# A change to a kernel

A Trainium2 kernel in raw Bass. Each change is traced through the code before it is run; then its result is given, and at the end why.

## The inputs

From the reference program:

~~~python
kernel_name = 'mk_decoder_preln_d1_seqx_r8_3d35d0'
~~~

The reference program's inputs, by name, type and shape:

~~~text
x: float32 [64, 128, 128]
ctx_1024: float32 [64, 120, 128]
mask_Bx1xS2x1_bk0: bool [64, 1, 120, 1]
L0_attn_W_DQ: float32 [128, 32]
L0_attn_W_UQ: float32 [32, 128]
L0_attn_W_QR: float32 [32, 64]
L0_attn_W_DKV: float32 [128, 32]
L0_attn_W_UK: float32 [32, 128]
L0_attn_W_UV: float32 [32, 128]
L0_attn_W_KR: float32 [128, 4]
L0_attn_W_O: float32 [128, 128]
L0_xattn_q1W: float32 [128, 128]
L0_xattn_w1W: float32 [128, 128]
L0_xattn_o1W: float32 [128, 128]
L0_xattn_q2W: float32 [128, 128]
L0_xattn_w2W: float32 [128, 128]
L0_xattn_o2W: float32 [128, 128]
L0_xattn_ffW1: float32 [128, 512]
L0_xattn_ffb1: float32 [512]
L0_xattn_ffW2: float32 [512, 128]
L0_xattn_ffb2: float32 [128]
L0_xattn_g1: float32 [128]
L0_xattn_b1: float32 [128]
L0_xattn_g2: float32 [128]
L0_xattn_b2: float32 [128]
L0_xattn_g3: float32 [128]
L0_xattn_b3: float32 [128]
L0_ffn_router_w: float32 [16, 128]
L0_ffn_router_b: float32 [16]
L0_ffn_expert_w: float32 [16, 128, 128]
~~~

## The kernel

This version passes the check below. Parts that the changes do not touch are left out, as marked.

~~~python
import math
from contextlib import ExitStack
import numpy as np
import concourse.bass as bass
from concourse import mybir
F32 = mybir.dt.float32
F16 = mybir.dt.float16
BF16 = mybir.dt.bfloat16
U8 = mybir.dt.uint8
ALU = mybir.AluOpType
ACT = mybir.ActivationFunctionType
AX = mybir.AxisListType.X
B, S, D = 64, 128, 128
SC = 120
H, DH, DR, DL = 16, 8, 4, 32
FF = 4 * D
E, TOPK = 16, 6
NJ, NG = 4, H // 4
QW = 4
NQ = B // QW
# ... lines 21 to 27 stand in the diff
MQ, MK, MV, MR = 0, H * DH, 2 * H * DH, 3 * H * DH
MEND = MR + H * DR + DR
ROWS_MLA = 2 * (DH + DR)
MLA, SA, CA = 0, 1, 2
LEAD = 16
class Signal:
    def __init__(self, sem, base=0):
        self.sem, self.base = sem, LEAD + base
    def at(self, n):
        return self.base + n
def apart(eng):
    eng.nop(nofuse=True)
def decoder_kernel(nc, a, out):
    ctx = ExitStack()
    with ctx:
        def sb(name, shape, dt=F32):
            return ctx.enter_context(nc.sbuf_tensor(name, shape, dt))
# ... lines 45 to 48 left out
        X = sb("X", [128, B, D])
        Y = sb("Y", [128, B, D])
        T = sb("T", [128, B, 128])
        L = sb("L", [128, B, E])
        id32 = sb("id32", [128, 128])
        id16 = sb("id16", [128, 128], F16)
        idb = sb("idb", [128, 128], BF16)
        cosT = sb("cosT", [128, DR])
        nsin = sb("nsin", [128, DR // 2])
        psin = sb("psin", [128, DR // 2])
# ... lines 59 to 65 stand in the diff
        w_uq = sb("w_uq", [DL, H * DH + H * DR])
        w_ukv = sb("w_ukv", [DL, 2 * H * DH])
        w_mla = sb("w_mla", [128, MEND])
        w_raw = sb("w_raw", [128, 4, D])
        w_x1 = sb("w_x1", [128, 2, D])
        w_x2 = sb("w_x2", [128, 2, D])
        w_o = sb("w_o", [128, 3, D])
# ... lines 73 to 76 left out
        gb = sb("gb", [128, 6, D])
# ... lines 78 to 88 left out
        st6 = sb("st6", [128, 2, 6])
        mv = sb("mv", [128, 2, 2])
        veps = sb("veps", [128, 2])
        rstd = sb("rstd", [128, 2])
        xn = sb("xn", [128, 2, D])
        cx = sb("cx", [SC, 2, D])
        xnT = sb("xnT", [128, 2, 256])
# ... lines 96 to 99 left out
        QK = sb("QK", [128, 2, 3, H, 32], F16)
        QKT = sb("QKT", [128, 2, 3, NG, 128], F16)
        V = sb("V", [128, 2, H, 32])
        negm = sb("negm", [128, 2, NJ, 32], BF16)
        mT = sb("mT", [128, 2, 128], BF16)
        nmr = sb("nmr", [128, 2, SC], BF16)
        P = sb("P", [128, 2, NJ, NG, 128])
        OT = sb("OT", [128, 2, NG * 128])
        rden = sb("rden", [128, 2, H])
        O = sb("O", [128, 2, D])
        OTT = sb("OTT", [128, 2, 128])
        st6c = sb("st6c", [128, 2, 6])
        mvc = sb("mvc", [128, 2, 2])
        vepsc = sb("vepsc", [128, 2])
        rstdc = sb("rstdc", [128, 2])
        r0 = sb("r0", [128, 2, D])
        r1 = sb("r1", [128, 2, D])
        r2 = sb("r2", [128, 2, D])
        SS = ps("SS", [128, NJ, NG, 128])
        B0 = ps("B0", [128, 512])
        B1 = ps("B1", [128, 2, NG, 128], F16)
        B2 = ps("B2", [128, 512])
# ... lines 122 to 127 stand in the diff
        s_init, s_small = sem("init_done"), sem("small_transposed")
        s_wt, s_wtc, s_wf, s_wfc = (sem(n) for n in
                                    ("wd_transposed", "wd_copied", "wf_product", "wf_copied"))
        s_mr, s_prep2, s_prep = sem("mask_terms"), sem("later_weights_ready"), sem("weights_ready")
        per_batch = {
# ... lines 133 to 139 stand in the diff
            "took": (1, 1, 1), "statsc": (0, 1, 1), "aggrc": (0, 1, 1), "vepsc": (0, 1, 1),
            "rstdc": (0, 1, 1), "nrm": (0, 1, 1), "gain": (0, 1, 1), "done": (0, 1, 1)}
        attn_sem = {n: sem(f"attn_{n}") for n in per_batch}
        sems = [{n: Signal(attn_sem[n], B * sum(c[:k])) for n, c in per_batch.items()} for k in range(3)]
        s_ctx = [sem("ctx_loaded0"), sem("ctx_loaded1")]
        NW2 = 4 + 2 + 4 + 6 + 3
        block = ctx.enter_context(nc.Block())
        def pe_step(pe, p, norm, proj, soft, vals, outp):
            q = 1 - p
# ... lines 149 to 154 stand in the diff
                for u in range(2):
                    for g in range(NG):
                        for j in (2 * u, 2 * u + 1):
                            if k == MLA:
                                r = slice(32 * j, 32 * j + ROWS_MLA)
                                pe.matmul(SS[:, j, g, :], QKT[r, p, 1, g, :], QKT[r, p, 0, g, :],
                                          start=True, stop=False)
                                mm = pe.matmul(SS[:, j, g, :], QKT[r, p, 2, g, :], QKT[r, p, 0, g, :],
                                               start=False, stop=True)
                            else:
                                r = slice(32 * j, 32 * j + 32)
                                pe.matmul(SS[0:nk, j, g, :], sel[32 * j:32 * j + NG, g, 0:nk],
                                          mT[32 * j:32 * j + NG, p, :], start=True, stop=False)
# ... lines 168 to 197 stand in the diff
                pe.transpose(B3[:, 0:128], xn[:, q, :], id32[:]).then_inc(m["xnT_ps"].sem, 1)
# ... lines 199 to 221 stand in the diff
                pe.wait_ge(m["xnT"].sem, m["xnT"].at(s + 2))
                pe.wait_ge(m["lo"].sem, m["lo"].at(s + 1))
                if k == MLA:
                    pe.matmul(B0[:, 0:MEND], xnT[:, q, 0:128], w_mla[:], start=True, stop=True
                              ).then_inc(m["proj"].sem, 1)
                elif k == SA:
                    pe.matmul(B0[:, 0:256], xnT[:, q, 0:128], w_x1[:].rearrange("p a n -> p (a n)"),
                              start=True, stop=True).then_inc(m["proj"].sem, 1)
                else:
# ... lines 231 to 251 stand in the diff
                pe.wait_ge(m["lo"].sem, m["lo"].at(s + 2))
                if outp:
                    pe.wait_ge(sems[outp[0]]["took"].sem, sems[outp[0]]["took"].at(outp[1] - 1))
                for t in range(2):
                    n = 128 if t == 0 else nk
                    for g in range(NG):
                        mm = pe.transpose(B1[:, t, g, 0:n],
                                          QK[0:n, q, t, 4 * g:4 * g + 4, :].rearrange("t h r -> t (h r)"),
                                          id16[0:n, 0:n])
                mm.then_inc(m["qkT_ps"].sem, 1)
# ... lines 262 to 282 stand in the diff
                m, nk = sems[k], SC if k == CA else S
                act.wait_ge(m["ST"].sem, m["ST"].at(2 * s + u + 1))
                act.wait_ge(m["PV"].sem, m["PV"].at(s - 1))
                o = P[0:nk, p, 2 * u:2 * u + 2].rearrange("k j g q -> k (j g q)")
                src = SS[0:nk, 2 * u:2 * u + 2].rearrange("k j g q -> k (j g q)")
                if k == CA:
                    apart(act)
                    act.activation(o, src, ACT.Exp, bias=maskbias[:, bass.ds(s, 1)], scale=SCALE_X
                                   ).then_inc(m["exp"].sem, 1)
# ... lines 292 to 299 stand in the diff
                act.wait_ge(m["xnT_ps"].sem, m["xnT_ps"].at(s + 2))
# ... lines 301 to 319 stand in the diff
                                   B0[:, 0:MV].rearrange("t (a h d) -> t a h d", a=2, d=DH),
                                   ACT.Copy).then_inc(m["hi"].sem, 1)
                    act.activation(V[:, q, :, 0:DH], B0[:, MV:MR].rearrange("t (h d) -> t h d", d=DH),
                                   ACT.Copy).then_inc(m["v"].sem, 1)
                else:
                    qv = B0[:, 0:128].rearrange("t (h o d) -> t h o d", o=1, d=DH).broadcast_to([128, H, 2, DH])
                    act.activation(QK[:, q, 0, :, 0:2 * DH].rearrange("t h (r d) -> t h r d", r=2), qv,
                                   ACT.Copy).then_inc(m["hi"].sem, 1)
                    if k == CA:
                        act.wait_ge(m["lo"].sem, m["lo"].at(s))
# ... lines 330 to 332 left out
                    act.activation(V[0:nk, q, :, 0:DH], B0[0:nk, 128:256].rearrange("t (h d) -> t h d", d=DH),
                                   ACT.Copy).then_inc(m["v"].sem, 1)
                    if k == CA:
                        act.wait_ge(m["kf"].sem, m["kf"].at(s + 2))
                        src = kf[0:nk, q, :]
                    else:
                        src = B0[0:nk, 128:256]
# ... lines 340 to 354 stand in the diff
                m = sems[MLA]
                v.wait_ge(m["exp"].sem, m["exp"].at(2 * s + u + 1))
                for j in (2 * u, 2 * u + 1):
                    ins = v.scalar_tensor_tensor(P[:, p, j], P[:, p, j], P_LO,
# ... lines 359 to 364 stand in the diff
                for u in range(2):
                    v.wait_ge(m["S"].sem, m["S"].at(2 * s + u + 1))
                    v.wait_ge(m["mT_ps"].sem, m["mT_ps"].at(s - 1))
                    v.tensor_reduce(negm[:, p, 2 * u:2 * u + 2, 0:NG], SS[:, 2 * u:2 * u + 2, :, 0:nk],
                                    AX, ALU.max, negate=True).then_inc(m["max"].sem, 1)
            if outp:
                k, s = outp
                m, i = sems[k], s - 2
                v.wait_ge(m["wo"].sem, m["wo"].at(s - 1))
                if k == MLA:
                    v.tensor_tensor(X[:, i, :], B1f[:, 0:128], X[:, i, :], ALU.add).then_inc(m["took"].sem, 1)
                else:
                    v.wait_ge(m["nrm"].sem, m["nrm"].at(s - 3))
# ... lines 378 to 422 stand in the diff
                v.wait_ge(m["hi"].sem, m["hi"].at((1 if k == MLA else 2) * (s + 2)))
                v.wait_ge(m["v"].sem, m["v"].at(s + 2))
                if k == MLA:
                    x = B0[:, MR:MEND].rearrange("t (h d) -> t h d", d=DR)
                    x2 = B0[:, MR:MEND].rearrange("t (h c e) -> t h c e", e=2, c=DR // 2)
                    y2 = rt2[:, q].rearrange("t h (c e) -> t h c e", e=2)
                    n = [128, H + 1, DR // 2]
# ... lines 430 to 432 left out
                    v.tensor_tensor(y2[:, :, :, 1], x2[:, :, :, 0], psin[:].unsqueeze(1).broadcast_to(n),
                                    ALU.mult).then_inc(m["t1"].sem, 1)
# ... lines 435 to 438 left out
                    v.wait_ge(m["lo"].sem, m["lo"].at(s))
                    v.tensor_tensor(rr[:, q], rt1[:, q], rt2[:, q], ALU.add).then_inc(m["rot"].sem, 1)
# ... lines 441 to 444 left out
                    v.tensor_copy(QK[:, q, 1, :, DH:DH + DR], kr).then_inc(m["rhi"].sem, 1)
# ... lines 446 to 448 left out
                    v.tensor_tensor(QK[:, q, 1, :, 2 * DH + DR:ROWS_MLA], kr, QK[:, q, 1, :, DH:DH + DR],
                                    ALU.subtract).then_inc(m["lo"].sem, 1)
                else:
                    ksrc = kf[0:nk, q, :] if k == CA else B0[0:nk, 128:256]
                    bc = lambda z, n: z.rearrange("t (h o d) -> t h o d", o=1, d=DH).broadcast_to([n, H, 2, DH])
                    v.tensor_tensor(QK[:, q, 0, :, 2 * DH:32].rearrange("t h (r d) -> t h r d", r=2),
                                    bc(B0[:, 0:128], 128),
                                    QK[:, q, 0, :, 0:2 * DH].rearrange("t h (r d) -> t h r d", r=2),
                                    ALU.subtract)
# ... lines 458 to 510 stand in the diff
                v.wait_ge(m["rstd"].sem, m["rstd"].at(s + 3))
                v.wait_ge(m["xnT_ps"].sem, m["xnT_ps"].at(s + 1))
                if k == SA:
# ... lines 514 to 524 stand in the diff
                k, s = norm
                m = sems[k]
                if isinstance(s, int):
                    po.wait_ge(sems[SA]["done"].sem, sems[SA]["done"].at(s + 3))
# ... lines 529 to 543 stand in the diff
                po.wait_ge(m["aggrc"].sem, m["aggrc"].at(s - 1))
                po.wait_ge(m["rstdc"].sem, m["rstdc"].at(s - 3))
                apart(po)
                po.tensor_scalar(vepsc[:, p:p + 1], mvc[:, p, 1:2], LN_EPS, None, ALU.add
                                 ).then_inc(m["vepsc"].sem, 1)
                po.wait_ge(m["vepsc"].sem, m["vepsc"].at(s - 1))
                po.wait_ge(m["nrm"].sem, m["nrm"].at(s - 3))
                po.tensor_tensor(rstdc[:, p:p + 1], vepsc[:, p:p + 1], neghalf[:, 1:2], ALU.pow
                                 ).then_inc(m["rstdc"].sem, 1)
            if norm and norm[0] != CA:
                k, s = norm
                m = sems[k]
                po.wait_ge(m["aggr"].sem, m["aggr"].at(s + 3))
                po.wait_ge(m["rstd"].sem, m["rstd"].at(s + 1))
                apart(po)
                po.tensor_scalar(veps[:, p:p + 1], mv[:, p, 1:2], LN_EPS, None, ALU.add).then_inc(m["veps"].sem, 1)
                po.wait_ge(m["veps"].sem, m["veps"].at(s + 3))
                po.wait_ge(m["xn"].sem, m["xn"].at(s + 1))
                po.tensor_tensor(rstd[:, p:p + 1], veps[:, p:p + 1], neghalf[:, 1:2], ALU.pow
                                 ).then_inc(m["rstd"].sem, 1)
            if norm and norm[0] == SA:
                k, s = norm
                m = sems[k]
                po.wait_ge(m["xn"].sem, m["xn"].at(s + 3))
                apart(po)
                po.tensor_copy(Y[:, s + 2, :], xn[:, p, :]).then_inc(m["nm"].sem, 1)
            if norm and norm[0] == CA:
                k, s = norm
                m = sems[k]
                po.wait_ge(m["S"].sem, m["S"].at(2 * (s + 1)))
                apart(po)
                po.tensor_copy(nmr[:, p, :], mask_terms[:, s + 2, :]).then_inc(m["nm"].sem, 1)
# ... lines 576 to 601 left out
        NHC = FF // 128
# ... lines 603 to 616 left out
        def mlp_pool_step(po, s, p, runs):
            q = 1 - p
            if runs(1):
                po.wait_ge(f["yT_ps"].sem, f["yT_ps"].at(s))
                po.tensor_copy(yb[:, q], Y[:, bass.ds(QW * (s + 1), QW), :]).then_inc(f["y"].sem, 1)
            if runs(-1):
                for ag, ve, rs in (("ag", "ve", "rs"), ("ag2", "ve2", "rs2")):
                    po.wait_ge(f[ag].sem, f[ag].at(s))
                    apart(po)
                    po.tensor_scalar(ve4[:], mv8[:, :, 1], LN_EPS, None, ALU.add).then_inc(f[ve].sem, 1)
# ... lines 627 to 629 left out
        def mlp_pe_step(pe, s, p, runs):
            q = 1 - p
            if runs(1):
# ... lines 633 to 635 left out
                for b in range(QW):
                    mm = pe.transpose(B0[:, b * 128:(b + 1) * 128], yb[:, q, b, :], id32[:])
                mm.then_inc(f["yT_ps"].sem, 1)
            if runs(-1):
                pe.wait_ge(f["o"].sem, f["o"].at(s))
                pe.wait_ge(f["r"].sem, f["r"].at(s - 1))
                for b in range(QW):
                    mm = pe.transpose(B3[:, b * 128:(b + 1) * 128], oT[:, q, b * 128:(b + 1) * 128], id32[:])
                mm.then_inc(f["b_ps"].sem, 1)
# ... lines 645 to 650 left out
            if runs(-2):
                pe.wait_ge(f["n2"].sem, f["n2"].at(s - 1))
                pe.wait_ge(f["t"].sem, f["t"].at(s - 2))
                for b in range(QW):
                    mm = pe.transpose(B1f[:, b * 128:(b + 1) * 128], t2[:, b, :], id32[:])
                mm.then_inc(f["t_ps"].sem, 1)
            if runs(0):
                pe.wait_ge(f["o"].sem, f["o"].at(s))
                for c in range(NHC):
                    pe.wait_ge(f["h"].sem, f["h"].at(NHC * s + c + 1))
                    mm = pe.matmul(B2[:], w_f2[:, c, :], hT[:, p, c, :], start=(c == 0), stop=(c == NHC - 1))
                mm.then_inc(f["o_ps"].sem, 1)
            if runs(-2):
# ... lines 664 to 668 left out
                for b in range(QW):
                    mm = pe.matmul(B0[:, b * E:(b + 1) * E], tT[:, p, b * 128:(b + 1) * 128], w_r[:],
# ... lines 671 to 768 left out
        def moe_gates(v, s, p):
# ... lines 770 to 794 left out
            v.tensor_scalar(g6[:, :, 1], g6[:, :, 0], MOE_EPS, None, ALU.add).then_inc(e["s6e"].sem, 1)
            v.wait_ge(e["s6e"].sem, e["s6e"].at(s + 1))
            v.reciprocal(g6[:, :, 2], g6[:, :, 1]).then_inc(e["r6"].sem, 1)
            v.wait_ge(e["r6"].sem, e["r6"].at(s + 1))
            v.tensor_tensor(gsel[:], graw[:], bc(g6[:, :, 2]), ALU.mult).then_inc(e["g1"].sem, 1)
            v.wait_ge(e["g1"].sem, e["g1"].at(s + 1))
            v.tensor_reduce(g6[:, :, 3], gsel[:], AX, ALU.add).then_inc(e["ga"].sem, 1)
# ... lines 802 to 805 left out
            v.reciprocal(g6[:, :, 1], g6[:, :, 0]).then_inc(e["gr"].sem, 1)
            v.wait_ge(e["gr"].sem, e["gr"].at(s + 1))
            v.wait_ge(e["sc"].sem, e["sc"].at(QW * (s - 1)))
            v.tensor_tensor(gate[:, p], gsel[:], bc(g6[:, :, 1]), ALU.mult).then_inc(e["gate"].sem, 1)
# ... lines 810 to 842 left out
        def moe_pool_step(po, s, p, runs):
# ... lines 844 to 848 left out
            if runs(0):
                for b in range(QW):
# ... lines 851 to 853 left out
                    po.tensor_tensor(padd[:, b2], sc[:, b2, 0:4], sc[:, b2, 4:8], ALU.add).then_inc(e["p1"].sem, 1)
# ... lines 855 to 859 left out
                    po.tensor_tensor(psum3[:, b2], padd[:, b2, 0], padd[:, b2, 1], ALU.add).then_inc(e["p3"].sem, 1)
        def moe_dve_step(v, s, p, runs):
            if runs(1):
                moe_logits(v, s + 1)
            if runs(0):
                v.wait_ge(e["gate"].sem, e["gate"].at(s + 1))
                for b in range(QW):
# ... lines 867 to 869 left out
                    for x in range(ND):
                        src = bank(b2, x // 4)[:, x % 4 * D:(x % 4 + 1) * D]
# ... lines 872 to 883 left out
                    v.scalar_tensor_tensor(ob[:, b2, :], acc[:, b2, (ND - 1) % 2, :], epsT[:, p, b:b + 1],
                                           psum3[:, b2], ALU.add, ALU.add).then_inc(e["out"].sem, 1)
            elif runs(1):
                moe_gates(v, s + 1, 1 - p)
        def moe_store(sp):
# ... lines 889 to 893 left out
            for b2 in range(2):
                sp.wait_ge(e_st[b2], 16 * (B // 2))
        @block.vector
        def _(v):
            v.memset(QK[:].rearrange("p a t h r -> p (a t h r)").bitcast(F32), 0.0)
            v.memset(V[:], 0.0).then_inc(s_init, 1)
# ... lines 900 to 906 stand in the diff
            v.tensor_copy(id16[:], id32[:])
            v.tensor_copy(idb[:], id32[:])
            v.tensor_copy(sel[:], sel32[:].unsqueeze(2).broadcast_to([128, NG, 128])).then_inc(s_init, 1)
            v.wait_ge(s_wt, 1)
            v.tensor_copy(w_dT[:, 0, :], B0[0:DL, 0:128])
# ... lines 912 to 915 left out
            v.tensor_copy(w_mla[:, MK:MR], B3[:, 0:256]).then_inc(s_prep, 1)
# ... lines 917 to 932 left out
            for k in (SA, CA):
                seam(v, dve_step, k)
                if k == SA:
                    v.wait_ge(sems[MLA]["took"].sem, sems[MLA]["took"].at(B))
                steady(v, dve_step, k)
            seam(v, dve_step, CA + 1)
            v.wait_ge(sems[CA]["done"].sem, sems[CA]["done"].at(B))
# ... lines 940 to 942 left out
        def warm_up(pe, k):
            pe.wait_ge(sems[k]["lo"].sem, sems[k]["lo"].at(3))
# ... lines 945 to 947 left out
        def _(pe):
# ... lines 949 to 951 left out
            pe.transpose(B0[0:DL, 128:256], w_dqkv[:, DL:2 * DL], id32[:]).then_inc(s_wt, 1)
            pe.wait_ge(s_wtc, 1)
            pe.matmul(B2[:, 0:192], w_dT[:, 0, :], w_uq[:], start=True, stop=True)
            pe.matmul(B3[:, 0:256], w_dT[:, 1, :], w_ukv[:], start=True, stop=True).then_inc(s_wf, 1)
# ... lines 956 to 960 left out
            pe.wait_ge(sems[MLA]["lo"].sem, sems[MLA]["lo"].at(B - 1))
            pe.transpose(B0[0:SC, 320:320 + B], mask_f[:], id32[0:B, 0:B])
            pe.transpose(B0[:, 256:256 + E], w_rt[:], id32[0:E, 0:E]).then_inc(s_small, 1)
# ... lines 964 to 969 left out
            pe.wait_ge(sems[CA]["done"].sem, sems[CA]["done"].at(B))
# ... lines 971 to 974 left out
        def _(act):
# ... lines 976 to 979 left out
            for k in (SA, CA):
                seam(act, act_step, k)
                if k == SA:
                    act.activation(mask_terms[:].rearrange("p b t -> p (b t)"),
                                   mask_rows[:].rearrange("p b t -> p (b t)"),
                                   ACT.Copy, scale=MASKED).then_inc(s_mr, 1)
                steady(act, act_step, k)
            seam(act, act_step, CA + 1)
            act.wait_ge(sems[CA]["done"].sem, sems[CA]["done"].at(B))
# ... lines 989 to 992 left out
        def _(po):
# ... lines 994 to 1004 left out
            po.wait_ge(sems[CA]["done"].sem, sems[CA]["done"].at(B))
# ... lines 1006 to 1084 left out
~~~

## The check

Each version is built for the chip and then run in the instruction-level simulator with its race detector on. The run must end, and the outputs must be finite and agree with the reference within bounds. A version can fail by a data race, a semaphore race, a deadlock, NaN or inf, wrong values, a read of memory that it has not written, or a refusal by the build. The simulator fills memory that was never written with NaN and refuses most reads of bytes that still belong to an earlier tile. The race detector takes semaphore waits and drains, with what follows from them, as order. Queue order serves between TensorE's matmuls and transposes, except in the row-tile case below; on another engine it does not order a compute instruction's write after an earlier compute instruction's read, whatever the distance. It also counts as data races, when nothing orders them, two engines on one PSUM bank and 32-partition quadrant, reads included; two matmuls from different row tiles of one tiling mode into one bank and quadrant; and two Pool instructions in which different Q7 cores both read or both write the same 16 partitions, the cores being counted from each operand's start partition. A wait on an engine's compute instruction covers its earlier compute instructions. Most reads of SBUF or PSUM bytes last written under another tensor's name are refused, padding included.

## Change 1, to the kernel above

~~~diff
--- before.py
+++ after.py
@@ -21,7 +21,7 @@
 LN_EPS = 1e-5
 MOE_EPS = 1e-10
 CLIP = 80.0
-MASKED = -1e9
+MASKED = -998244352.0
 SCALE_MLA = 1.0 / math.sqrt(DH + DR)
 SCALE_X = 1.0 / math.sqrt(DH)
 P_LO = math.exp(-CLIP * SCALE_MLA)
@@ -59,7 +59,7 @@
         causal = sb("causal", [128, 128])
         sel32 = sb("sel32", [128, NG])
         sel = sb("sel", [128, NG, 128], BF16)
-        onesb = sb("onesb", [128, 128], BF16)
+        mean = sb("mean", [128, 128], BF16)
         neghalf = sb("neghalf", [128, 4])
         w_dqkv = sb("w_dqkv", [128, 2 * DL])
         w_dT = sb("w_dT", [DL, 2, 128])
@@ -122,6 +122,7 @@
         B3 = ps("B3", [128, 512])
         B1f = B1[:].rearrange("r t g k -> r (t g k)").bitcast(F32)
         B3b = B3[:, 256:320].bitcast(BF16)
+        B3k = B3[:, 128:384].bitcast(F16)
         s_x0, s_x1 = sem("x_first"), sem("x_rest")
         s_c, s_w, s_w2, s_m = (sem(n) for n in
                                ("consts_loaded", "mla_weights_loaded", "weights_loaded", "mask_loaded"))
@@ -133,7 +134,7 @@
             "stats": (1, 1, 0), "aggr": (1, 1, 0), "veps": (1, 1, 0), "rstd": (1, 1, 0), "xn": (1, 1, 1),
             "xnT_ps": (1, 1, 1), "xnT": (1, 1, 1), "proj": (1, 1, 1), "v": (1, 1, 1), "kf": (0, 0, 1),
             "hi": (1, 2, 2), "lo": (1, 1, 1), "t1": (1, 0, 0), "rot": (1, 0, 0), "rhi": (1, 0, 0),
-            "kb": (1, 0, 0), "qkT_ps": (2, 1, 1), "qkT_ps2": (1, 0, 0), "qkT": (1, 1, 1), "nm": (0, 1, 1),
+            "kb": (1, 0, 0), "kbT_ps": (1, 0, 0), "kbT": (1, 0, 0), "qkT_ps": (1, 1, 1), "qkT": (1, 1, 1), "nm": (0, 1, 1),
             "S": (0, 2, 2), "max": (0, 2, 2), "mT_ps": (0, 1, 1), "mT": (0, 1, 1), "ST": (2, 2, 2),
             "exp": (2, 2, 2), "clip": (2, 0, 0), "PV": (1, 1, 1), "OT": (1, 1, 1), "OTt": (1, 1, 1),
             "rden": (1, 1, 1), "O": (1, 1, 1), "O_ps": (1, 1, 1), "OTT": (1, 1, 1), "wo": (1, 1, 1),
@@ -149,6 +150,7 @@
             def score_pass(k, s, m, nk):
                 if k == MLA:
                     pe.wait_ge(m["qkT"].sem, m["qkT"].at(s + 1))
+                    pe.wait_ge(m["kbT"].sem, m["kbT"].at(s + 1))
                     pe.wait_ge(m["exp"].sem, m["exp"].at(2 * s))
                 else:
                     pe.wait_ge(m["mT"].sem, m["mT"].at(s + 1))
@@ -168,30 +170,18 @@
                                 mm = pe.matmul(SS[0:nk, j, g, :], QKT[r, p, 1, g, 0:nk], QKT[r, p, 0, g, :],
                                                start=False, stop=True)
                     mm.then_inc(m["ST"].sem, 1)
-            if soft and soft[0] != MLA:
-                k, s = soft
-                m, nk = sems[k], SC if k == CA else S
-                pe.wait_ge(m["qkT"].sem, m["qkT"].at(s + 1))
-                if k == CA:
-                    pe.wait_ge(m["nm"].sem, m["nm"].at(s + 1))
-                pe.wait_ge(m["exp"].sem, m["exp"].at(2 * s))
-                for u in range(2):
-                    for g in range(NG):
-                        for j in (2 * u, 2 * u + 1):
-                            r = slice(32 * j, 32 * j + 32)
-                            if k == CA:
-                                pe.matmul(SS[:, j, g, 0:nk], onesb[32 * j:32 * j + 1, :],
-                                          nmr[32 * j:32 * j + 1, p, :], start=True, stop=False)
-                            mm = pe.matmul(SS[:, j, g, 0:nk], QKT[r, p, 0, g, :], QKT[r, p, 1, g, 0:nk],
-                                           start=(k != CA), stop=True)
-                    mm.then_inc(m["S"].sem, 1)
-            if soft and soft[0] == MLA:
-                score_pass(*soft, sems[MLA], S)
             if proj:
                 k, s = proj
                 m, nk = sems[k], SC if k == CA else S
                 pe.wait_ge(m["xn"].sem, m["xn"].at(s + 2))
-                pe.wait_ge(m["OTT"].sem, m["OTT"].at(s - 1))
+                pe.wait_ge(m["xnT"].sem, m["xnT"].at(s + 1))
+                if k == MLA:
+                    pe.wait_ge(m["kbT"].sem, m["kbT"].at(s + 1))
+                if k == SA and isinstance(s, int):
+                    pe.wait_ge(sems[MLA]["kbT"].sem, sems[MLA]["kbT"].at(B))
+                if k != MLA:
+                    pe.wait_ge(m["mT"].sem, m["mT"].at(s))
+                pe.wait_ge(m["OTT"].sem, m["OTT"].at(s - 2))
                 if k == CA:
                     pe.wait_ge(s_ctx[q], 8 * (s + 1 - q) + 16)
                     pe.transpose(B3[:, 128:128 + nk], cx[:, q, :], id32[0:nk, 0:nk])
@@ -199,23 +189,35 @@
             if outp:
                 k, s = outp
                 m = sems[k]
-                pe.wait_ge(m["OTT"].sem, m["OTT"].at(s - 1))
-                pe.wait_ge(m["qkT"].sem, m["qkT"].at(s + 1 if proj or soft else B))
-                pe.matmul(B1f[:, 0:128], OTT[:, p, :], w_o[:, k, :], start=True, stop=True
-                          ).then_inc(m["wo"].sem, 1)
-            if vals:
-                k, s = vals
+                pe.wait_ge(m["O"].sem, m["O"].at(s - 1))
+                if not proj:
+                    pe.wait_ge(m["OTT"].sem, m["OTT"].at(s - 2))
+                    pe.wait_ge(m["mT"].sem, m["mT"].at(B if not soft else s))
+                    pe.wait_ge(m["xnT"].sem, m["xnT"].at(B))
+                pe.transpose(B3[:, 384:512], O[:, p, :], id32[:]).then_inc(m["O_ps"].sem, 1)
+            if soft and soft[0] != MLA:
+                k, s = soft
                 m, nk = sems[k], SC if k == CA else S
-                pe.wait_ge(m["v"].sem, m["v"].at(s))
-                pe.wait_ge(m["O"].sem, m["O"].at(s - 1))
+                pe.wait_ge(m["qkT"].sem, m["qkT"].at(s + 1))
+                if k == SA and isinstance(s, int):
+                    pe.wait_ge(sems[MLA]["exp"].sem, sems[MLA]["exp"].at(2 * B))
+                if k == CA:
+                    pe.wait_ge(m["nm"].sem, m["nm"].at(s + 1))
                 for u in range(2):
-                    pe.wait_ge((m["clip"] if k == MLA else m["exp"]).sem, (m["clip"] if k == MLA else m["exp"]).at(2 * s + u - 1))
+                    pe.wait_ge(m["exp"].sem, m["exp"].at(2 * s + u - 1))
+                    if k == CA:
+                        for j in (2 * u, 2 * u + 1):
+                            pe.matmul(SS[:, j, :, 0:nk], mean[:],
+                                      nmr[:, p, :].unsqueeze(1).broadcast_to([128, NG, nk]),
+                                      start=True, stop=False)
                     for g in range(NG):
                         for j in (2 * u, 2 * u + 1):
-                            mm = pe.matmul(B2[32 * j:32 * j + 32, g * 128:(g + 1) * 128],
-                                           V[0:nk, q, 4 * g + j, :], P[0:nk, q, j, g, :],
-                                           start=True, stop=True)
-                mm.then_inc(m["PV"].sem, 1)
+                            r = slice(32 * j, 32 * j + 32)
+                            mm = pe.matmul(SS[:, j, g, 0:nk], QKT[r, p, 0, g, :], QKT[r, p, 1, g, 0:nk],
+                                           start=(k != CA), stop=True)
+                    mm.then_inc(m["S"].sem, 1)
+            if soft and soft[0] == MLA:
+                score_pass(*soft, sems[MLA], S)
             if proj:
                 k, s = proj
                 m, nk = sems[k], SC if k == CA else S
@@ -231,21 +233,36 @@
                     pe.matmul(B0[:, 0:128], xnT[:, q, 0:128], w_x2[:, 0, :], start=True, stop=True)
                     pe.matmul(B0[0:nk, 128:256], xnT[:, q, 128:128 + nk], w_x2[:, 1, :],
                               start=True, stop=True).then_inc(m["proj"].sem, 1)
+            if outp:
+                k, s = outp
+                m = sems[k]
+                pe.wait_ge(m["OTT"].sem, m["OTT"].at(s - 1))
+                if soft:
+                    pe.wait_ge(sems[soft[0]]["qkT"].sem, sems[soft[0]]["qkT"].at(soft[1] + 1))
+                pe.matmul(B1f[:, 0:128], OTT[:, p, :], w_o[:, k, :], start=True, stop=True
+                          ).then_inc(m["wo"].sem, 1)
+            if vals:
+                k, s = vals
+                m, nk = sems[k], SC if k == CA else S
+                done = m["clip"] if k == MLA else m["exp"]
+                pe.wait_ge(m["v"].sem, m["v"].at(s))
+                pe.wait_ge(m["O"].sem, m["O"].at(s - 1))
+                for u in range(2):
+                    pe.wait_ge(done.sem, done.at(2 * s + u - 1))
+                    for g in range(NG):
+                        for j in (2 * u, 2 * u + 1):
+                            mm = pe.matmul(B2[32 * j:32 * j + 32, g * 128:(g + 1) * 128],
+                                           V[0:nk, q, 4 * g + j, :], P[0:nk, q, j, g, :],
+                                           start=True, stop=True)
+                mm.then_inc(m["PV"].sem, 1)
             if soft and soft[0] != MLA:
                 k, s = soft
                 m = sems[k]
                 pe.wait_ge(m["max"].sem, m["max"].at(2 * s + 2))
-                pe.wait_ge(m["xnT"].sem, m["xnT"].at(s + 2 if proj else B))
+                pe.wait_ge(m["xnT"].sem, m["xnT"].at(s + 2 if proj and proj[0] == k else B))
+                if outp:
+                    pe.wait_ge(sems[outp[0]]["OTT"].sem, sems[outp[0]]["OTT"].at(outp[1] - 1))
                 pe.transpose(B3b, negm[:, p].rearrange("t j r -> t (j r)"), idb[:]).then_inc(m["mT_ps"].sem, 1)
-            if vals:
-                k, s = vals
-                m = sems[k]
-                pe.wait_ge(m["OT"].sem, m["OT"].at(s))
-                for g in range(NG):
-                    mm = pe.transpose(B2[:, g * 128:(g + 1) * 128], OT[:, q, g * 128:(g + 1) * 128], id32[:])
-                mm.then_inc(m["OTt"].sem, 1)
-            if soft and soft[0] != MLA:
-                score_pass(*soft, sems[soft[0]], SC if soft[0] == CA else S)
             if proj:
                 k, s = proj
                 m, nk = sems[k], SC if k == CA else S
@@ -262,21 +279,22 @@
             if vals:
                 k, s = vals
                 m = sems[k]
-                pe.wait_ge(m["O"].sem, m["O"].at(s))
-                if soft and soft[0] != MLA:
-                    pe.wait_ge(sems[soft[0]]["mT"].sem, sems[soft[0]]["mT"].at(soft[1] + 1))
-                elif proj:
-                    pe.wait_ge(sems[proj[0]]["xnT"].sem, sems[proj[0]]["xnT"].at(proj[1] + 2))
-                pe.transpose(B3[:, 0:128], O[:, q, :], id32[:]).then_inc(m["O_ps"].sem, 1)
+                pe.wait_ge(m["OT"].sem, m["OT"].at(s))
+                for g in range(NG):
+                    mm = pe.transpose(B2[:, g * 128:(g + 1) * 128], OT[:, q, g * 128:(g + 1) * 128], id32[:])
+                mm.then_inc(m["OTt"].sem, 1)
+            if soft and soft[0] != MLA:
+                score_pass(*soft, sems[soft[0]], SC if soft[0] == CA else S)
             if proj and proj[0] == MLA:
                 k, s = proj
                 m = sems[k]
-                pe.wait_ge(m["qkT_ps2"].sem, m["qkT_ps2"].at(s + 2))
                 pe.wait_ge(m["kb"].sem, m["kb"].at(s + 2))
+                if outp:
+                    pe.wait_ge(m["OTT"].sem, m["OTT"].at(s - 1))
                 for g in range(NG):
-                    mm = pe.transpose(B1[:, 0, g, :],
+                    mm = pe.transpose(B3k[:, g * 128:(g + 1) * 128],
                                       QK[:, q, 2, 4 * g:4 * g + 4, :].rearrange("t h r -> t (h r)"), id16[:])
-                mm.then_inc(m["qkT_ps"].sem, 1)
+                mm.then_inc(m["kbT_ps"].sem, 1)
         def act_step(act, p, norm, proj, soft, vals, outp):
             q = 1 - p
             def exps(k, s, u):
@@ -292,8 +310,6 @@
                 else:
                     act.activation(o, src, ACT.Exp, scale=SCALE_MLA if k == MLA else SCALE_X
                                    ).then_inc(m["exp"].sem, 1)
-            if soft and soft[0] == MLA:
-                exps(*soft, 0)
             if proj:
                 k, s = proj
                 m, nk = sems[k], SC if k == CA else S
@@ -301,19 +317,22 @@
                 act.wait_ge(m["proj"].sem, m["proj"].at(s))
                 n = 128 + nk if k == CA else 128
                 act.activation(xnT[:, q, 0:n], B3[:, 0:n], ACT.Copy).then_inc(m["xnT"].sem, 1)
+            if outp:
+                k, s = outp
+                m = sems[k]
+                act.wait_ge(m["O_ps"].sem, m["O_ps"].at(s - 1))
+                act.wait_ge(m["wo"].sem, m["wo"].at(s - 3))
+                act.activation(OTT[:, p, :], B3[:, 384:512], ACT.Copy).then_inc(m["OTT"].sem, 1)
             if soft and soft[0] == MLA:
-                exps(*soft, 1)
-            if vals:
-                k, s = vals
-                m = sems[k]
-                act.wait_ge(m["PV"].sem, m["PV"].at(s))
-                act.wait_ge(m["OTt"].sem, m["OTt"].at(s - 2))
-                act.activation(OT[:, q, :], B2[:], ACT.Copy).then_inc(m["OT"].sem, 1)
+                for u in range(2):
+                    exps(*soft, u)
             if proj:
                 k, s = proj
                 m, nk = sems[k], SC if k == CA else S
                 act.wait_ge(m["proj"].sem, m["proj"].at(s + 2))
-                act.wait_ge(m["qkT_ps"].sem, m["qkT_ps"].at(2 * s if k == MLA else s))
+                act.wait_ge(m["qkT_ps"].sem, m["qkT_ps"].at(s))
+                if k == MLA:
+                    act.wait_ge(m["kb"].sem, m["kb"].at(s))
                 act.wait_ge(m["PV"].sem, m["PV"].at(s))
                 if k == MLA:
                     act.activation(QK[:, q, 0:2, :, 0:DH],
@@ -340,15 +359,29 @@
                     act.activation(QK[0:nk, q, 1].rearrange("t h (r z d) -> t h r z d", r=2, z=2)[:, :, :, 0, :],
                                    src.rearrange("t (h o d) -> t h o d", o=1, d=DH).broadcast_to([nk, H, 2, DH]),
                                    ACT.Copy).then_inc(m["hi"].sem, 1)
+            if vals:
+                k, s = vals
+                m = sems[k]
+                act.wait_ge(m["PV"].sem, m["PV"].at(s))
+                act.wait_ge(m["OTt"].sem, m["OTt"].at(s - 2))
+                act.activation(OT[:, q, :], B2[:], ACT.Copy).then_inc(m["OT"].sem, 1)
+            if proj and proj[0] == MLA:
+                k, s = proj
+                m = sems[k]
+                act.wait_ge(m["lo"].sem, m["lo"].at(s + 2))
+                act.wait_ge(m["kbT_ps"].sem, m["kbT_ps"].at(s))
+                h = DH + DR
+                act.activation(QK[:, q, 2, :, 0:h], QK[:, q, 1, :, h:2 * h], ACT.Copy)
+                act.activation(QK[:, q, 2, :, h:2 * h], QK[:, q, 1, :, 0:h], ACT.Copy).then_inc(m["kb"].sem, 1)
             if soft and soft[0] != MLA:
                 for u in range(2):
                     exps(*soft, u)
-            if vals:
-                k, s = vals
-                m = sems[k]
-                act.wait_ge(m["O_ps"].sem, m["O_ps"].at(s))
-                act.wait_ge(m["wo"].sem, m["wo"].at(s - 2))
-                act.activation(OTT[:, q, :], B3[:, 0:128], ACT.Copy).then_inc(m["OTT"].sem, 1)
+            if proj and proj[0] == MLA:
+                k, s = proj
+                m = sems[k]
+                act.wait_ge(m["kbT_ps"].sem, m["kbT_ps"].at(s + 2))
+                act.wait_ge(m["ST"].sem, m["ST"].at(2 * s))
+                act.activation(QKT[:, q, 2].rearrange("r g k -> r (g k)"), B3k, ACT.Copy).then_inc(m["kbT"].sem, 1)
         def dve_step(v, p, norm, proj, soft, vals, outp):
             q = 1 - p
             def clip(s, u):
@@ -359,6 +392,23 @@
                                                  causal[:].unsqueeze(1).broadcast_to([128, NG, 128]),
                                                  ALU.max, ALU.min)
                 ins.then_inc(m["clip"].sem, 1)
+            if norm and norm[0] != CA:
+                k, s = norm
+                m = sems[k]
+                if k == SA and isinstance(s, int):
+                    v.wait_ge(sems[MLA]["took"].sem, sems[MLA]["took"].at(s + 3))
+                v.wait_ge(m["aggr"].sem, m["aggr"].at(s + 1))
+                apart(v)
+                v.bn_stats(st6[:, p, :], X[:, s + 2, :]).then_inc(m["stats"].sem, 1)
+            if norm and norm[0] != CA:
+                k, s = norm
+                m = sems[k]
+                v.wait_ge(m["stats"].sem, m["stats"].at(s + 3))
+                v.wait_ge(m["xn"].sem, m["xn"].at(s + 1))
+                apart(v)
+                v.bn_aggr(mv[:, p, :], st6[:, p, :]).then_inc(m["aggr"].sem, 1)
+            if soft and soft[0] == MLA:
+                clip(soft[1], 0)
             if soft and soft[0] != MLA:
                 k, s = soft
                 m, nk = sems[k], SC if k == CA else S
@@ -378,45 +428,6 @@
                     if k == SA:
                         v.wait_ge(m["nm"].sem, m["nm"].at(s - 1))
                     v.tensor_tensor(r0[:, p, :], B1f[:, 0:128], Y[:, i, :], ALU.add).then_inc(m["took"].sem, 1)
-            if soft and soft[0] == MLA:
-                clip(soft[1], 0)
-                clip(soft[1], 1)
-            if soft and soft[0] != MLA:
-                k, s = soft
-                m = sems[k]
-                v.wait_ge(m["mT_ps"].sem, m["mT_ps"].at(s + 1))
-                v.wait_ge(m["ST"].sem, m["ST"].at(2 * s - 2))
-                v.tensor_copy(mT[:, p, :], B3b).then_inc(m["mT"].sem, 1)
-            if outp and outp[0] != MLA:
-                k, s = outp
-                m = sems[k]
-                v.wait_ge(m["took"].sem, m["took"].at(s - 1))
-                v.wait_ge(m["aggrc"].sem, m["aggrc"].at(s - 3))
-                apart(v)
-                v.bn_stats(st6c[:, p, :], r0[:, p, :]).then_inc(m["statsc"].sem, 1)
-            if vals:
-                k, s = vals
-                m = sems[k]
-                v.wait_ge(m["OTt"].sem, m["OTt"].at(s))
-                v.wait_ge(m["O"].sem, m["O"].at(s - 2))
-                ot = B2[:].rearrange("t (h r) -> t h r", r=32)
-                v.reciprocal(rden[:, q, :], ot[:, :, DH]).then_inc(m["rden"].sem, 1)
-            if outp and outp[0] != MLA:
-                k, s = outp
-                m = sems[k]
-                v.wait_ge(m["statsc"].sem, m["statsc"].at(s - 1))
-                v.wait_ge(m["nrm"].sem, m["nrm"].at(s - 3))
-                apart(v)
-                v.bn_aggr(mvc[:, p, :], st6c[:, p, :]).then_inc(m["aggrc"].sem, 1)
-            if vals:
-                k, s = vals
-                m = sems[k]
-                v.wait_ge(m["rden"].sem, m["rden"].at(s))
-                v.wait_ge(m["O_ps"].sem, m["O_ps"].at(s - 2))
-                o = (O[:, q, :].rearrange("t (h d) -> t h d", d=DH) if k == MLA
-                     else O[:, q, :].rearrange("t (d h) -> t h d", d=DH))
-                v.tensor_tensor(o, ot[:, :, 0:DH], rden[:, q, :].unsqueeze(2).broadcast_to([128, H, DH]),
-                                ALU.mult).then_inc(m["O"].sem, 1)
             if proj:
                 k, s = proj
                 m, nk = sems[k], SC if k == CA else S
@@ -458,53 +469,32 @@
                     kv = QK[0:nk, q, 1].rearrange("t h (r z d) -> t h r z d", r=2, z=2)
                     v.tensor_tensor(kv[:, :, :, 1, :], bc(ksrc, nk), kv[:, :, :, 0, :],
                                     ALU.subtract).then_inc(m["lo"].sem, 1)
-            if outp and outp[0] != MLA:
-                k, s = outp
-                m = sems[k]
-                v.wait_ge(m["rstdc"].sem, m["rstdc"].at(s - 1))
-                v.wait_ge(m["gain"].sem, m["gain"].at(s - 3))
-                v.tensor_scalar(r1[:, p, :], r0[:, p, :], mvc[:, p, 0:1], rstdc[:, p:p + 1],
-                                ALU.subtract, ALU.mult).then_inc(m["nrm"].sem, 1)
-            if norm and norm[0] != CA:
-                k, s = norm
-                m = sems[k]
-                if k == SA and isinstance(s, int):
-                    v.wait_ge(sems[MLA]["took"].sem, sems[MLA]["took"].at(s + 3))
-                v.wait_ge(m["aggr"].sem, m["aggr"].at(s + 1))
-                apart(v)
-                v.bn_stats(st6[:, p, :], X[:, s + 2, :]).then_inc(m["stats"].sem, 1)
-            if outp and outp[0] != MLA:
-                k, s = outp
-                m = sems[k]
-                v.wait_ge(m["nrm"].sem, m["nrm"].at(s - 1))
-                v.wait_ge(m["done"].sem, m["done"].at(s - 3))
-                v.tensor_tensor(r2[:, p, :], r1[:, p, :], gb[:, 2 * (k - 1), :], ALU.mult
-                                ).then_inc(m["gain"].sem, 1)
-            if norm and norm[0] != CA:
-                k, s = norm
-                m = sems[k]
-                v.wait_ge(m["stats"].sem, m["stats"].at(s + 3))
-                v.wait_ge(m["xn"].sem, m["xn"].at(s + 1))
-                apart(v)
-                v.bn_aggr(mv[:, p, :], st6[:, p, :]).then_inc(m["aggr"].sem, 1)
-            if outp and outp[0] != MLA:
-                k, s = outp
-                m = sems[k]
-                v.wait_ge(m["gain"].sem, m["gain"].at(s - 1))
-                v.tensor_tensor(Y[:, s - 2, :], r2[:, p, :], gb[:, 2 * (k - 1) + 1, :], ALU.add
-                                ).then_inc(m["done"].sem, 1)
+            if soft and soft[0] == MLA:
+                clip(soft[1], 1)
+            if soft and soft[0] != MLA:
+                k, s = soft
+                m = sems[k]
+                v.wait_ge(m["mT_ps"].sem, m["mT_ps"].at(s + 1))
+                v.wait_ge(m["ST"].sem, m["ST"].at(2 * s - 2))
+                v.tensor_copy(mT[:, p, :], B3b).then_inc(m["mT"].sem, 1)
             if proj:
                 k, s = proj
                 m, nk = sems[k], SC if k == CA else S
-                v.wait_ge(m["qkT_ps"].sem, m["qkT_ps"].at(2 * s + 3 if k == MLA else s + 2))
+                v.wait_ge(m["qkT_ps"].sem, m["qkT_ps"].at(s + 2))
                 v.wait_ge(m["ST"].sem, m["ST"].at(2 * s))
-                dst = QKT[:, q].rearrange("r t g k -> r (t g k)")
-                src = B1[:].rearrange("r t g k -> r (t g k)")
                 if k == CA:
                     v.tensor_copy(QKT[:, q, 0].rearrange("r g k -> r (g k)"), B1[:, 0].rearrange("r g k -> r (g k)"))
                     v.tensor_copy(QKT[:, q, 1, :, 0:nk], B1[:, 1, :, 0:nk]).then_inc(m["qkT"].sem, 1)
                 else:
-                    v.tensor_copy(dst[:, 0:1024], src).then_inc((m["qkT_ps2"] if k == MLA else m["qkT"]).sem, 1)
+                    v.tensor_copy(QKT[:, q, 0:2].rearrange("r t g k -> r (t g k)"),
+                                  B1[:].rearrange("r t g k -> r (t g k)")).then_inc(m["qkT"].sem, 1)
+            if outp and outp[0] != MLA:
+                k, s = outp
+                m = sems[k]
+                v.wait_ge(m["took"].sem, m["took"].at(s - 1))
+                v.wait_ge(m["aggrc"].sem, m["aggrc"].at(s - 3))
+                apart(v)
+                v.bn_stats(st6c[:, p, :], r0[:, p, :]).then_inc(m["statsc"].sem, 1)
             if norm and norm[0] != CA:
                 k, s = norm
                 m = sems[k]
@@ -514,11 +504,49 @@
                     v.wait_ge(m["nm"].sem, m["nm"].at(s + 1))
                 v.tensor_scalar(xn[:, p, :], X[:, s + 2, :], mv[:, p, 0:1], rstd[:, p:p + 1],
                                 ALU.subtract, ALU.mult).then_inc(m["xn"].sem, 1)
-            if proj and proj[0] == MLA:
-                k, s = proj
-                m = sems[k]
-                v.wait_ge(m["qkT_ps"].sem, m["qkT_ps"].at(2 * s + 4))
-                v.tensor_copy(dst[:, 1024:1536], src[:, 0:512]).then_inc(m["qkT"].sem, 1)
+            if outp and outp[0] != MLA:
+                k, s = outp
+                m = sems[k]
+                v.wait_ge(m["statsc"].sem, m["statsc"].at(s - 1))
+                v.wait_ge(m["nrm"].sem, m["nrm"].at(s - 3))
+                apart(v)
+                v.bn_aggr(mvc[:, p, :], st6c[:, p, :]).then_inc(m["aggrc"].sem, 1)
+            if vals:
+                k, s = vals
+                m = sems[k]
+                v.wait_ge(m["OTt"].sem, m["OTt"].at(s))
+                v.wait_ge(m["O"].sem, m["O"].at(s - 2))
+                ot = B2[:].rearrange("t (h r) -> t h r", r=32)
+                v.reciprocal(rden[:, q, :], ot[:, :, DH]).then_inc(m["rden"].sem, 1)
+            if vals:
+                k, s = vals
+                m = sems[k]
+                v.wait_ge(m["rden"].sem, m["rden"].at(s))
+                v.wait_ge(m["O_ps"].sem, m["O_ps"].at(s - 2))
+                o = (O[:, q, :].rearrange("t (h d) -> t h d", d=DH) if k == MLA
+                     else O[:, q, :].rearrange("t (d h) -> t h d", d=DH))
+                v.tensor_tensor(o, ot[:, :, 0:DH], rden[:, q, :].unsqueeze(2).broadcast_to([128, H, DH]),
+                                ALU.mult).then_inc(m["O"].sem, 1)
+            if outp and outp[0] != MLA:
+                k, s = outp
+                m = sems[k]
+                v.wait_ge(m["rstdc"].sem, m["rstdc"].at(s - 1))
+                v.wait_ge(m["gain"].sem, m["gain"].at(s - 3))
+                v.tensor_scalar(r1[:, p, :], r0[:, p, :], mvc[:, p, 0:1], rstdc[:, p:p + 1],
+                                ALU.subtract, ALU.mult).then_inc(m["nrm"].sem, 1)
+            if outp and outp[0] != MLA:
+                k, s = outp
+                m = sems[k]
+                v.wait_ge(m["nrm"].sem, m["nrm"].at(s - 1))
+                v.wait_ge(m["done"].sem, m["done"].at(s - 3))
+                v.tensor_tensor(r2[:, p, :], r1[:, p, :], gb[:, 2 * (k - 1), :], ALU.mult
+                                ).then_inc(m["gain"].sem, 1)
+            if outp and outp[0] != MLA:
+                k, s = outp
+                m = sems[k]
+                v.wait_ge(m["gain"].sem, m["gain"].at(s - 1))
+                v.tensor_tensor(Y[:, s - 2, :], r2[:, p, :], gb[:, 2 * (k - 1) + 1, :], ALU.add
+                                ).then_inc(m["done"].sem, 1)
         def pool_step(po, p, norm, proj, soft, vals, outp):
             q = 1 - p
             if norm and norm[0] == CA:
@@ -529,15 +557,6 @@
                 po.wait_ge(m["xnT_ps"].sem, m["xnT_ps"].at(s + 1))
                 apart(po)
                 po.tensor_copy(xn[:, p, :], Y[:, s + 2, :]).then_inc(m["xn"].sem, 1)
-            if proj and proj[0] == MLA:
-                k, s = proj
-                m = sems[k]
-                po.wait_ge(m["lo"].sem, m["lo"].at(s + 2))
-                po.wait_ge(m["qkT_ps"].sem, m["qkT_ps"].at(2 * s))
-                h = DH + DR
-                apart(po)
-                po.tensor_copy(QK[:, q, 2, :, 0:h], QK[:, q, 1, :, h:2 * h])
-                po.tensor_copy(QK[:, q, 2, :, h:2 * h], QK[:, q, 1, :, 0:h]).then_inc(m["kb"].sem, 1)
             if outp and outp[0] != MLA:
                 k, s = outp
                 m = sems[k]
@@ -900,7 +919,7 @@
             v.wait_ge(s_init, 1)
             v.memset(V[:, :, :, DH:DH + 1], 1.0)
             v.memset(negm[:], 0.0)
-            v.memset(onesb[:], 1.0)
+            v.memset(mean[:], 1.0 / 128)
             v.memset(neghalf[:], -0.5)
             v.memset(p18[:], -1.0)
             v.wait_ge(s_c, 16 * 6)
~~~

### Trace

1. Hunks in order.
- Constants: `MASKED` changes; `onesb` becomes `mean`; view `B3k` (F16 on B3 columns 128 to 383) is added.
- Semaphores: `kbT_ps` and `kbT` come in, `qkT_ps2` goes, `qkT_ps` is one per MLA batch.
- PE `score_pass`: adds a `kbT` wait.
- PE front: the xn transpose has new waits; the O transpose moves here, into `B3[:, 384:512]`; the CA mask term becomes a K=128 matmul with `mean`.
- PE middle and end: wo, PV, mT, OT transposes reordered; kb transposes go to `B3k`.
- ACT: OTT copy moved after the xnT copy and reads B3 384:512; kb copies moved from Pool; new `kbT` evacuation.
- DVE: reordered; the second QKT copy is gone. Pool: kb copies gone. Memset: `mean` = 1/128.

2. `MASKED`. 998244352 = 119 * 2^23, seven significant bits, exact in bf16. It is what bf16 makes of 1e9, so the mask copy in `nmr` does not change.

3. `mean`. 1/128 is exact in bf16. The matmul sums 128 partitions of `nmr`, each partial sum being k * 119 * 2^16 with k up to 128, exact in fp32. The result is the mask value if all partitions hold the same row; the load of `mask_rows` is left out. `po.tensor_copy(nmr[:, p, :], mask_terms[:, s + 2, :])` writes all 128 partitions, so no unwritten row is read if that source is whole. The output `SS[:, j, :, 0:nk]` is 4 x 120 columns, inside one bank. `start=True` clears the bank, and each g then adds with `start=False` on its own columns. The first matmul uses the whole array and the next the 32-row tile j, so they are not two row tiles of one mode. `nmr` is ready by the `nm` wait at s+1. `mean` is written under its own name in the init code.

4. Operand rules of the new instructions. `B3k` is 256 fp32 columns, 512 F16 elements, and four transposes of 128 fill it from even, 4-byte-aligned starts. The transpose output dtype equals that of QK (F16). ACT reads F16 from PSUM, which is allowed, and writes `QKT[:, q, 2]` in SBUF. The kb copies on ACT are SBUF to SBUF.

5. Could the new ACT kb copies lose an order? They read QK parts 0 and 1's last writer after `lo.at(s + 2)`. The write to QK part 2 waits `kbT_ps.at(s)`, the transpose of batch s-1 in the same slot. The PE transposes wait `kb.at(s + 2)`. `hi` for batch s+1 waits `kb.at(s)` before overwriting part 1. DVE writes of part 1 follow `hi`. Ordered.

6. `kbT` evacuation: waits `kbT_ps.at(s + 2)` and `ST.at(2 * s)`, the last score pass that read QKT slot q. `score_pass` waits `kbT.at(s + 1)`. The next step's B3 write waits `kbT.at(s + 1)` in the proj branch. Before the kb transposes, PE waits `kb.at(s + 2)`, whose ACT instruction follows the xnT and OTT copies; those have their semaphores waited on as well (`xnT.at(s + 2)`, `OTT.at(s - 1)`). B3 is free there.

7. Does a cycle of waits exist in a steady MLA step, say s = 10? PE: xn transpose (xnT_ps 12), O transpose (needs O 9, made in step 9), scores, proj (needs xnT 12), wo (OTT 9), PV (clip up to 20, finished in step 9), qkT, OT transposes, kb transposes. ACT: xnT, OTT, exps, hi (PV 10), v, OT, kb (lo 12), kbT. DVE: stats, clip, took (wo 9), lo (hi 12), clip, qkT, O. Each wait points at something that the other engine reaches without waiting back. No cycle appears.

8. B3 at the front of the PE step, since three regions share one bank. The lines with proj and outp both present:
`pe.wait_ge(m["xnT"].sem, m["xnT"].at(s + 1))`, `pe.wait_ge(m["OTT"].sem, m["OTT"].at(s - 2))`, then `pe.transpose(B3[:, 0:128], xn[:, q, :], id32[:]).then_inc(m["xnT_ps"].sem, 1)`. These cover older readers. Next, `pe.wait_ge(m["O"].sem, m["O"].at(s - 1))`, and the three extra waits stand only under `if not proj:`. Then `pe.transpose(B3[:, 384:512], O[:, p, :], id32[:])`.

9. Does anything hold the O transpose back from ACT's read of `B3[:, 0:n]`? ACT's side is `act.wait_ge(m["xnT_ps"].sem, m["xnT_ps"].at(s + 2))`, `act.wait_ge(m["proj"].sem, m["proj"].at(s))`, `act.activation(xnT[:, q, 0:n], B3[:, 0:n], ACT.Copy)`. At s = 10 it is released at xnT_ps 12, raised by the transpose just before the O transpose. The `proj` value 10 belongs to an earlier step. `O_ps` is waited on by ACT only afterwards, for the OTT copy. A wait on the xn transpose covers earlier PE instructions, never the later O transpose.

10. Other direction: does O 9 imply xnT 12? O 9 comes from DVE in step 9, through `rden` and `OTt`, for batch 8. The xnT copy for batch 11 belongs to step 10 and feeds proj later in step 10. It is not in O 9's history. PE's wait `xnT.at(s + 2)` stands before the proj matmul, after the O transpose. So the write and the read are unordered both ways.

11. The columns are disjoint (0:128 against 384:512), but both use bank B3 and all four quadrants. The Trainium skill's PSUM page states that TensorE writing while ScalarE reads one bank and quadrant raises a collision even at disjoint columns, and asks for guarding by bank and quadrant. The check counts that as a data race. First occurrence: the first step with proj and outp together, about s = 2 of MLA; SA and CA repeat it, CA with a wider read of 248 columns.

12. Remaining B3 places. The mT transpose waits `xnT` and, with outp, `OTT`; it is clean. Next step's xn transpose waits `mT.at(s)`. The wo matmul into B1f waits `qkT` of the soft batch. PV waits `O.at(s - 1)` before overwriting B2. These hold.

13. Weighing: values and termination look sound as far as the printed lines show. The pair in steps 8 to 11 has no ordering on any schedule and recurs nearly every step, so the race detector is expected to report PE against ACT on bank B3 first.

Verdict before the run: it fails with a data race (chance of passing: 8 in 100).

### Result

The version failed with a data race.

~~~text
PsumBankConflict: PSUM bank conflict (core 0): Activation READ(B3) and the earlier PE WRITE(B3) both use PSUM bank 7, partitions 0-31, and nothing orders them: the earlier instruction is PE instruction #135 and engine Activation is only synchronized with PE instructions through #134.
Prior Instruction I-2913 :  PE Matmult wait:S[attn_O]>=R[PE_tmp_2910] out=[dt.float32@B3_set+384:[[512, 128], [1, 128]]] in=[dt.float32@id32_set:[[128, 128], [1, 128]], dt.float32@O_set:[[256, 128], [1, 128]]] start_tensor_calc=True stop_tensor_calc=True is_transpose=True tile_size=(128, 128) tile_position=(0, 0)  update:S[attn_O_ps]++1
Current Instruction I-5387 : ACT Activation wait:S[attn_proj]>=R[Activation_tmp_5384] out=[dt.float32@xnT_set+256:[[512, 128], [1, 128]]] in=[dt.float32@B3_set:[[512, 128], [1, 128]], 0, 1, 0] func=ActivationFunctionType.Copy  update:S[attn_xnT]++1
~~~

## Trying a fix

Steps 8 to 11 found it: I-2913 is the O transpose to B3+384, PE #135; I-5387 is ACT's `xnT` copy, synchronized through #134. PE must await `xnT` first. Separately, DVE `xn` awaits Pool `rstd`, queued behind `aggrc`, which DVE issues after `xn`: a deadlock, mended too.

~~~diff
--- before.py
+++ after.py
@@ -195,4 +195,6 @@
                     pe.wait_ge(m["mT"].sem, m["mT"].at(B if not soft else s))
                     pe.wait_ge(m["xnT"].sem, m["xnT"].at(B))
+                else:
+                    pe.wait_ge(sems[proj[0]]["xnT"].sem, sems[proj[0]]["xnT"].at(proj[1] + 2))
                 pe.transpose(B3[:, 384:512], O[:, p, :], id32[:]).then_inc(m["O_ps"].sem, 1)
             if soft and soft[0] != MLA:
@@ -496,4 +498,8 @@
                 apart(v)
                 v.bn_stats(st6c[:, p, :], r0[:, p, :]).then_inc(m["statsc"].sem, 1)
+                v.wait_ge(m["statsc"].sem, m["statsc"].at(s - 1))
+                v.wait_ge(m["nrm"].sem, m["nrm"].at(s - 3))
+                apart(v)
+                v.bn_aggr(mvc[:, p, :], st6c[:, p, :]).then_inc(m["aggrc"].sem, 1)
             if norm and norm[0] != CA:
                 k, s = norm
@@ -505,11 +511,4 @@
                 v.tensor_scalar(xn[:, p, :], X[:, s + 2, :], mv[:, p, 0:1], rstd[:, p:p + 1],
                                 ALU.subtract, ALU.mult).then_inc(m["xn"].sem, 1)
-            if outp and outp[0] != MLA:
-                k, s = outp
-                m = sems[k]
-                v.wait_ge(m["statsc"].sem, m["statsc"].at(s - 1))
-                v.wait_ge(m["nrm"].sem, m["nrm"].at(s - 3))
-                apart(v)
-                v.bn_aggr(mvc[:, p, :], st6c[:, p, :]).then_inc(m["aggrc"].sem, 1)
             if vals:
                 k, s = vals
~~~

The new wait puts ACT's B3 read before the O transpose; that copy needs only the preceding xn transpose and an older `proj`, so no cycle forms. Moving `aggrc` before `xn` lets Pool pass its vepsc wait and raise `rstd` in SA. All other printed counts recount cleanly. The risk lies in unprinted seam and warm-up lines and in a further bank conflict hidden behind the first message. Chance of passing: 77 in 100.

The patched version stopped with an error in the simulator.

~~~text
RuntimeError: I-3993: start=False matmul into SS outside an open accumulation group in that PSUM bank (none started, already stopped, or the data belongs to another group): missing start=True?
~~~

### A second try, on top of the first

The bank conflict is gone and no deadlock shows; another fault that the first one hid now stops the run. I-3993 is a matmul into `SS` with `start=False`. In the CA branch one `mean` matmul opens a group over all four `g` of bank `j`, 4 x 120 columns, with `stop=False`. The QKT matmul for g = 0 then has `start=(k != CA), stop=True`, which ends the group. The QKT matmul for g = 1 in the same bank again has `start=False`, with nothing open. The other printed `start=False` matmuls into `SS`, in `score_pass`, each directly follow their own `start=True`. Giving each g its own opener mends this. The K=128 `mean` product can stay, split by g, as every finished g keeps its data when the next start clears only the bits.

~~~diff
--- before.py
+++ after.py
@@ -208,12 +208,9 @@
                 for u in range(2):
                     pe.wait_ge(m["exp"].sem, m["exp"].at(2 * s + u - 1))
-                    if k == CA:
-                        for j in (2 * u, 2 * u + 1):
-                            pe.matmul(SS[:, j, :, 0:nk], mean[:],
-                                      nmr[:, p, :].unsqueeze(1).broadcast_to([128, NG, nk]),
-                                      start=True, stop=False)
                     for g in range(NG):
                         for j in (2 * u, 2 * u + 1):
                             r = slice(32 * j, 32 * j + 32)
+                            if k == CA:
+                                pe.matmul(SS[:, j, g, 0:nk], mean[:], nmr[:, p, :], start=True, stop=False)
                             mm = pe.matmul(SS[:, j, g, 0:nk], QKT[r, p, 0, g, :], QKT[r, p, 1, g, 0:nk],
                                            start=(k != CA), stop=True)
~~~

Each bank now sees start, stop, start, stop by g, the pattern the passing version used with `onesb`. The sum of 128 equal rows times 1/128 is unchanged and exact. The `mean` matmul uses the whole array and the next one row tile j, so they are not row tiles of one mode. What remains at risk is that CA has not yet run to its end, where a later conflict or a wrong mask value could still show. Chance of passing: 82 in 100.

The patched version passed the check.

The run confirms the patched version under the checker; it was not run on a chip. The patch cures the bank conflict and gives up the overlap of the O transpose with the `xnT` copy, and the single `mean` matmul over four g. The `aggrc` move was never tested alone, so the deadlock is read from the code, not proven by a run. The first try named unprinted lines and a further bank conflict as its risks; an accumulation group in printed lines was refused instead. The second try's own opener for each g meets the simulator's rule and mends no fault that a chip would meet.

## Why change 1 failed

The rule for the conflict is in the Trainium skill's PSUM page: two engines may not use one bank and quadrant at once, even at disjoint columns. The earlier kernel put the O transpose late in the step, behind `mT` or `xnT` at `proj[1] + 2`, and the mT transpose itself waited on `xnT`. On a chip an overlap raises PSUM_COLLISION and can give ACT wrong data (not run).

The second rule is the simulator's, as its message puts it: a `start=False` matmul like these needs a group that is still open in its bank. By the same PSUM page the stop flag has no observable effect on trn2, and a matmul without the start flag adds where the written-bits are set, so there each g would have added onto the one `mean` product (not run). The earlier kernel gave each g its own `onesb` matmul with `start=True`, directly before the QKT matmul that stopped it.

The deadlock's rule is that a queue blocked at a wait issues nothing behind it. Before the change DVE issued `aggrc` ahead of `xn`, so Pool could pass on to `rstd`.

The trace in hindsight. The forecast of a data race was right, and for the right cause; steps 8 to 11 decided it.

Two more things were missed. Step 3 accepts that "each g then adds with `start=False`", but each of those matmuls also has `stop=True`, and the simulator refused a `start=False` matmul into SS. Step 7 looks for a cycle of waits in an MLA step only. In an SA step with norm and outp, Pool waits on `aggrc` before it raises `rstd`, while DVE's `xn` waits on `rstd` ahead of `aggrc`. So step 13's "values and termination look sound" does not hold for termination in SA.

Step 5 is false at "They read QK parts 0 and 1's last writer": the new copies read only part 1 and write part 2. The ordering it derives still holds.

Step 3 also rests on the left-out load of `mask_rows`. The patched version keeps `mean`, the kb copies on ACT and the `kbT` chain and passes, which supports steps 5, 6 and 12 for the checker only.

To carry over. When a TensorE write is moved, check each access by another engine to the same PSUM bank and 32-partition quadrant: either that access waits for the write, or the write waits for that access, even if the columns are disjoint. Then, for the simulator, recount each accumulation group's start and stop, and look for wait cycles in each phase, not in one.
